# A change to a kernel

A Trainium2 kernel in raw Bass. Each change is traced through the code before it is run; then its result is given, and at the end why.

## The inputs

From the reference program:

~~~python
kernel_name = 'mk_decoder_postln_d4_seqx_r8_d5ea24'
~~~

The reference program's inputs, by name, type and shape:

~~~text
x: float32 [32, 64, 128]
ctx_1024: float32 [32, 64, 128]
mask_1x1xSxS2_bk0: bool [1, 1, 64, 64]
mask_Bx1x1xS2_ik0: int32 [32, 1, 1, 64]
mask_1x1xSxS2_ik0: int32 [1, 1, 64, 64]
L0_attn_wq: float32 [128, 128]
L0_attn_bq: float32 [128]
L0_attn_wk: float32 [128, 128]
L0_attn_bk: float32 [128]
L0_attn_wv: float32 [128, 128]
L0_attn_bv: float32 [128]
L0_attn_wo: float32 [128, 128]
L0_attn_bo: float32 [128]
L0_xattn_Wq_c: float32 [128, 128]
L0_xattn_bq_c: float32 [128]
L0_xattn_Wk_s: float32 [128, 128]
L0_xattn_bk_s: float32 [128]
L0_xattn_Wv_s: float32 [128, 128]
L0_xattn_bv_s: float32 [128]
L0_xattn_Wq_s: float32 [128, 128]
L0_xattn_bq_s: float32 [128]
L0_xattn_Wk_c: float32 [128, 128]
L0_xattn_bk_c: float32 [128]
L0_xattn_Wv_c: float32 [128, 128]
L0_xattn_bv_c: float32 [128]
L0_xattn_Wg: float32 [128, 256]
L0_xattn_bg: float32 [128]
L0_ffn_wqkv: float32 [2, 128, 1536]
L0_ffn_q_scale: float32 [2, 64]
L0_ffn_k_scale: float32 [2, 64]
L0_ffn_wo: float32 [2, 512, 128]
L0_ffn_ln_g: float32 [2, 128]
L0_ffn_ln_b: float32 [2, 128]
L0_ffn_w1: float32 [2, 128, 682]
L0_ffn_b1: float32 [2, 682]
L0_ffn_w2: float32 [2, 341, 128]
L0_ffn_b2: float32 [2, 128]
L1_attn_wq: float32 [1024, 128]
L1_attn_w_kv_down: float32 [64, 128]
L1_attn_w_k_up: float32 [1024, 64]
L1_attn_w_v_up: float32 [1024, 64]
L1_attn_wo: float32 [128, 1024]
L1_xattn_Wq: float32 [128, 128]
L1_xattn_Wk: float32 [128, 128]
L1_xattn_Wv: float32 [128, 128]
L1_xattn_Wo: float32 [128, 128]
L1_xattn_bo: float32 [128]
L1_ffn_Wr: float32 [8, 128]
L1_ffn_br: float32 [8]
L1_ffn_W1: float32 [8, 512, 128]
L1_ffn_b1: float32 [8, 512]
L1_ffn_W2: float32 [8, 128, 512]
L1_ffn_b2: float32 [8, 128]
L2_attn_Wq: float32 [128, 128]
L2_attn_bq: float32 [128]
L2_attn_Wk: float32 [128, 128]
L2_attn_bk: float32 [128]
L2_attn_Wv: float32 [128, 128]
L2_attn_bv: float32 [128]
L2_attn_Wo: float32 [128, 128]
L2_attn_bo: float32 [128]
L2_xattn_Wq: float32 [128, 128]
L2_xattn_bq: float32 [128]
L2_xattn_Wk: float32 [128, 128]
L2_xattn_bk: float32 [128]
L2_xattn_Wv: float32 [128, 128]
L2_xattn_bv: float32 [128]
L2_xattn_Wo: float32 [128, 128]
L2_xattn_bo: float32 [128]
L2_ffn_gate_w: float32 [128, 8]
L2_ffn_gate_b: float32 [8]
L2_ffn_w1: float32 [8, 128, 512]
L2_ffn_b1: float32 [8, 512]
L2_ffn_w2: float32 [8, 512, 128]
L2_ffn_b2: float32 [8, 128]
L3_attn_Wq: float32 [128, 128]
L3_attn_bq: float32 [128]
L3_attn_Wk: float32 [128, 128]
L3_attn_bk: float32 [128]
L3_attn_Wv: float32 [128, 128]
L3_attn_bv: float32 [128]
L3_attn_Wo: float32 [128, 128]
L3_attn_bo: float32 [128]
L3_attn_token_positions: int32 [256]
L3_xattn_Wq: float32 [128, 128]
L3_xattn_bq: float32 [128]
L3_xattn_Wk: float32 [128, 128]
L3_xattn_bk: float32 [128]
L3_xattn_Wv: float32 [128, 128]
L3_xattn_bv: float32 [128]
L3_ffn_kernel: bfloat16 [128, 128]
L3_ffn_input_scale: float32 [1]
L3_ffn_kernel_scale: float32 [1]
L3_ffn_bias: bfloat16 [128]
~~~

## The kernel

This version passes the check below. Parts that the changes do not touch are left out, as marked.

~~~python
from contextlib import ExitStack
import numpy as np
import concourse.bass as bass
from concourse import mybir
F32 = mybir.dt.float32
BF16 = mybir.dt.bfloat16
FP8 = mybir.dt.float8e4
U8 = mybir.dt.uint8
I32 = mybir.dt.int32
ALU = mybir.AluOpType
ACT = mybir.ActivationFunctionType
X_AXIS = mybir.AxisListType.X
ds = bass.ds
P = 128
B, S, D = 32, 64, 128
TILES = B * S // P
SEQS = P // S
STREAMS = (0, 1)
# ... lines 19 to 21 left out
H8, HD8 = 16, 8
# ... lines 23 to 38 left out
PREFIX = {L0_ATTN: "a0", L0_CROSS: "x0", L1_CROSS: "x1", L2_ATTN: "a2", L2_CROSS: "x2", L3_ATTN: "a3", L3_CROSS: "x3"}
# ... lines 40 to 47 left out
FIRES = {
    "x_staged": FINISHED, "x_turned": TILED, "xT_ready": TILED,
    "projected": NARROW + (L0_CROSS,), "rope_biased": ROPED, "rope_scaled": ROPED,
    "qk_ready": NARROW + (L0_CROSS,), "values_ready": ATTN + (L0_CROSS,), "keys_spread": NARROW,
    "scores_ready": ATTN + (L0_CROSS,), "max_ready": ATTN + (L0_CROSS,), "scores_shifted": ATTN + (L0_CROSS,),
    "probs_ready": ATTN + (L0_CROSS,), "probs_turned": ATTN + (L0_CROSS,), "probsT_ready": ATTN + (L0_CROSS,),
    "mixed": ATTN + (L0_CROSS,), "sums_inverted": ATTN + (L0_CROSS,), "heads_normal": ATTN + (L0_CROSS,),
    "heads_turned": HAS_OUT, "headsT_ready": HAS_OUT, "y_ready": tuple(p for p in FINISHED if p != L3_CROSS),
# ... lines 56 to 63 left out
    "v_projected": WIDE + NARROW,
# ... lines 65 to 82 left out
def program(nc, packs, dram, out):
    with ExitStack() as ctx:
# ... lines 85 to 102 left out
        def part(pack, name):
            first, cols = packs[pack][1][name]
            return weights[pack][:, first:first + cols]
        ident = part("const", "ident")
        ones_row = sb("ones_row", [1, P])
# ... lines 108 to 142 left out
        values8 = [sb(f"values8_{s}", [P, H8 // 2, SEQS, 2, HD8 + 1]) for s in STREAMS]
        heads_out = [sb(f"heads_out{s}", [P, D]) for s in STREAMS]
        outT = [sb(f"outT{s}", [P, 2, P]) for s in STREAMS]
# ... lines 146 to 152 left out
        def bank(s, b, lo=0, hi=512):
            return ps[s][:, b, lo:hi]
        def pair(s, b):
            return ps[s][:, b:b + 2, :].rearrange("p a n -> p (a n)")
        signal = {n: sem(n) for n in FIRES}
# ... lines 158 to 181 left out
            def wait(self, name, s, alone=False):
                self.eng.wait_ge(signal[name], at(name, self.ph, self.v, s))
                if alone:
                    self.eng.nop(nofuse=True)
# ... lines 186 to 209 left out
        def mm(o, lhsT, rhs, start=True, stop=True):
            return nc.tensor.matmul(o, lhsT, rhs, start=start, stop=stop, skip_group_check=True)
# ... lines 212 to 222 left out
        def turn_x_pe(t, s):
            t.wait("x_staged", s)
            nc.tensor.transpose(bank(s, 0, 0, P), xs[s][:, :], ident).then_inc(signal["x_turned"], 1)
# ... lines 226 to 234 left out
        def norm_pool(t, s):
            t.wait("ln_var", s)
            nc.gpsimd.tensor_tensor(rstd[s][:, :], var_eps[s][:, :], minus_half[:, 0:1], ALU.pow)\
                .then_inc(signal["ln_rstd"], 1)
        def finish_vector(t, y, dst, ready="y_ready", outer=False, src=None):
# ... lines 240 to 242 left out
        def sum_vector(t, y, dst, ready="y_ready", outer=False, src=None):
# ... lines 244 to 271 left out
        def norm_vector(t, dst):
            for s in STREAMS:
                t.wait("ln_rstd", s)
                nc.vector.tensor_scalar(tile_of(dst, t, s), total[s][:, :],
                                        moments[s][:, 0:1], rstd[s][:, 0:1], ALU.subtract, ALU.mult)\
                    .then_inc(tile_done, 1)
        def softmax_vector(t, heads, streams=STREAMS):
            half = heads // 2
            for s in streams:
                t.wait("scores_ready", s)
                sc = ps[s][:, 2:4, 0:half * S].rearrange("p a (h k) -> p a h k", h=half)
                mx = maxima[s][:, 0:heads].rearrange("p (a h) -> p a h", a=2)
                nc.vector.reduce_max(mx, sc, X_AXIS).then_inc(signal["max_ready"], 1)
                t.wait("max_ready", s)
                nc.vector.tensor_tensor(probs(s)[:, 0:heads * S].rearrange("p (a h k) -> p a h k", a=2, h=half), sc,
                                        mx.unsqueeze(3).broadcast_to([P, 2, half, S]),
                                        ALU.subtract).then_inc(signal["scores_shifted"], 1)
        def exp_scalar(t, heads, scale, streams=STREAMS):
            n = heads * S
            for s in streams:
                t.wait("scores_shifted", s)
                nc.scalar.activation(probs(s)[:, 0:n], probs(s)[:, 0:n], ACT.Exp, scale=scale)\
                    .then_inc(signal["probs_ready"], 1)
        def probsT_scalar(t, heads):
            n = heads * S
            for s in STREAMS:
                t.wait("probs_turned", s)
                nc.scalar.copy(probsT(s)[:, 0:n], pair(s, 2)[:, 0:n]).then_inc(signal["probsT_ready"], 1)
        def turn_probs_pe(t, heads, streams=STREAMS):
            for s in streams:
                t.wait("probs_ready", s)
                for j in range(heads // 2):
                    last = nc.tensor.transpose(pair(s, 2)[:, j * P:(j + 1) * P], probs(s)[:, j * P:(j + 1) * P], ident)
                last.then_inc(signal["probs_turned"], 1)
        def roped(s):
            return big(s, 0)
        def query8(s):
            return big(s, 1, 256).rearrange("p (h b t) -> p h b t", h=2, b=SEQS)
        def key8(s):
            return big(s, 1)[:, 256:384]
        def keys_wide(s):
            return big(s, 2)
        def probs(s):
            return big(s, 5)
        def probsT(s):
            return big(s, 6)
        VAL = H8 // 2 * 4 * (HD8 + 1)
        def has_out(ph):
            return ph != L3_CROSS
        def narrow_pool(pool):
            def run(phases):
                pool.wait_ge(ctx_loaded, 16)
# ... lines 324 to 348 stand in the diff
            def run(phases):
                for ph in phases:
                    pe.wait_ge(loaded[PREFIX[ph]], 16)
                if L2_ATTN in phases:
                    pe.wait_ge(loaded["alibi"], 16)
                def project(t, s):
                    ph, w = t.ph, PREFIX[t.ph]
                    src = cs[s] if ph in GIVEN_CTX else xT[s]
                    kinds = [("wq", xT[s]), ("wk", src)]
                    if ph in ROPED:
                        kinds += [("wq_swapped", xT[s]), ("wk_swapped", src)]
                    for n, (name, rhs) in enumerate(kinds):
                        for half in range(2):
                            for b in range(SEQS):
                                last = mm(ps[s][b * S:(b + 1) * S, 0, n * P + half * S:n * P + (half + 1) * S],
                                          part(w, name)[:, half * S:(half + 1) * S], rhs[:, b * S:(b + 1) * S])
                    last.then_inc(signal["projected"], 1)
                def project_values(t, s):
                    ph, w = t.ph, PREFIX[t.ph]
                    src = cs[s] if ph in GIVEN_CTX else xT[s]
                    for par in range(2):
                        for b in range(SEQS):
                            o = ps[s][par * S:(par + 1) * S, 0, b * S:(b + 1) * S]
                            last = mm(o, src[:, b * S:(b + 1) * S], part(w, "wv")[:, par * S:(par + 1) * S],
                                      stop=has_out(ph))
                            if not has_out(ph):
                                last = mm(o, ones_row[:, 0:S], part("rows", "x3_bv")[:, par * S:(par + 1) * S],
                                          start=False)
                    last.then_inc(signal["v_projected"], 1)
                def score(t, s):
                    ph = t.ph
                    opened = ph != L2_CROSS
                    for half in range(2):
                        if ph == L2_ATTN:
                            for n in range(3):
                                mm(bank(s, 2 + half), ident16[:, :], alibi16[:, n, half * 512:(half + 1) * 512],
                                   start=(n == 0), stop=False)
                        elif opened:
                            table = {L1_CROSS: own16, L3_CROSS: pads_tile[s]}.get(ph, causal16)
                            mm(bank(s, 2 + half), ident16[:, :], table[:, :].unsqueeze(1).broadcast_to([P, 8, S]),
                               stop=False)
                        last = mm(bank(s, 2 + half), query8(s)[:, half, :, :].rearrange("p b t -> p (b t)"),
                                  keys_wide(s)[:, half * 512:(half + 1) * 512], start=not opened)
                    last.then_inc(signal["scores_ready"], 1)
                def mix(t, s):
                    t.wait("values_ready", s)
                    for j in range(H8 // 2):
                        last = mm(bank(s, 1, j * 36, (j + 1) * 36), probsT(s)[:, j * P:(j + 1) * P],
                                  values8[s][:, j, :, :, :].rearrange("p b a d -> p (b a d)"))
                    last.then_inc(signal["mixed"], 1)
                def body(tail, middle, front):
                    for s in STREAMS:
                        if tail:
                            tail.wait("probsT_ready", s)
# ... lines 403 to 433 stand in the diff
                piped3(pe, phases, body)
            return run
        def narrow_scalar(act):
            def run(phases):
                for ph in phases:
                    act.wait_ge(loaded[PREFIX[ph]], 16)
                scale = float(1.0 / np.sqrt(np.float32(HD8)))
                def body(tail, middle, front):
                    if middle:
                        for s in STREAMS:
                            middle.wait("v_projected", s)
                            if tail:
                                tail.wait("mixed", s)
                            for par in range(2):
                                rows = slice(par * S, (par + 1) * S)
                                for b in range(SEQS):
                                    last = nc.scalar.copy(
# ... lines 451 to 456 stand in the diff
                    if tail and has_out(tail.ph):
                        for s in STREAMS:
                            tail.wait("heads_turned", s)
                            if tail.ph == L1_CROSS:
                                nc.scalar.copy(outT[s][:, 0, :], bank(s, 1, VAL, VAL + P))\
                                    .then_inc(signal["headsT_ready"], 1)
                            else:
# ... lines 464 to 470 stand in the diff
        def narrow_vector(dve):
            def run(phases):
                for ph in phases:
                    dve.wait_ge(loaded[PREFIX[ph]], 16)
                def spread_query(s, make):
                    for b in range(SEQS):
                        make(query8(s)[b * S:(b + 1) * S, :, b, :], slice(b * S, (b + 1) * S))
                def queries_and_keys(t, s):
                    ph, w = t.ph, PREFIX[t.ph]
                    def halves(x):
                        return x.rearrange("p (h t) -> p h t", h=2)
                    t.wait("projected", s)
                    if ph in ROPED:
                        n8 = roped(s)[:, 0:512].rearrange("p (n t) -> p n t", n=8)
                        nc.vector.tensor_tensor(n8, bank(s, 0).rearrange("p (n t) -> p n t", n=8),
                                                part(w, "bias").unsqueeze(2).broadcast_to([P, 8, S]), ALU.add)\
                            .then_inc(signal["rope_biased"], 1)
                        t.wait("rope_biased", s)
                        f4 = roped(s)[:, 0:512].rearrange("p (f n t) -> p f n t", f=2, n=4)
                        table = part("const", "rope8").rearrange("p (f t) -> p f t", f=2)
                        nc.vector.tensor_tensor(f4, f4, table.unsqueeze(2).broadcast_to([P, 2, 4, S]), ALU.mult)\
                            .then_inc(signal["rope_scaled"], 1)
                        t.wait("rope_scaled", s)
                        spread_query(s, lambda o, r: nc.vector.tensor_tensor(
                            o, halves(roped(s)[r, 0:128]), halves(roped(s)[r, 256:384]), ALU.add))
                        nc.vector.tensor_tensor(key8(s), roped(s)[:, 128:256], roped(s)[:, 384:512], ALU.add)\
                            .then_inc(signal["qk_ready"], 1)
                    elif ph == L1_CROSS:
                        spread_query(s, lambda o, r: nc.vector.tensor_copy(o, halves(ps[s][r, 0, 0:128])))
                        nc.vector.tensor_copy(key8(s), bank(s, 0, 128, 256)).then_inc(signal["qk_ready"], 1)
                    else:
                        spread_query(s, lambda o, r: nc.vector.tensor_tensor(
                            o, halves(ps[s][r, 0, 0:128]),
                            part(w, "bias")[r, 0:2].unsqueeze(2).broadcast_to([S, 2, S]), ALU.add))
                        nc.vector.tensor_tensor(halves(key8(s)), halves(bank(s, 0, 128, 256)),
                                                part(w, "bias")[:, 2:4].unsqueeze(2).broadcast_to([P, 2, S]), ALU.add)\
                            .then_inc(signal["qk_ready"], 1)
                dve.wait_ge(tile_done, 2 + 16 * phases[0])
                def normal_heads(t, s):
                    t.wait("mixed", s)
                    for b in range(SEQS):
                        rows = slice(b * S, (b + 1) * S)
                        sums = ps[s][rows, 1, 0:VAL].rearrange("p (j b n d) -> p j b n d", j=8, b=SEQS, n=2)
                        last = nc.vector.reciprocal(inv_sum[s][rows, :].rearrange("p (j n) -> p j n", n=2),
                                                    sums[:, :, b, :, HD8])
                    last.then_inc(signal["sums_inverted"], 1)
                    t.wait("sums_inverted", s)
                    for b in range(SEQS):
                        rows = slice(b * S, (b + 1) * S)
                        mix = ps[s][rows, 1, 0:VAL].rearrange("p (j b n d) -> p j b n d", j=8, b=SEQS, n=2)
                        last = nc.vector.tensor_tensor(
                            heads_out[s][rows, :].rearrange("p (j n d) -> p j n d", j=8, n=2),
                            mix[:, :, b, :, 0:HD8],
                            inv_sum[s][rows, :].rearrange("p (j n) -> p j n", n=2).unsqueeze(3)
                            .broadcast_to([S, 8, 2, HD8]), ALU.mult)
                    last.then_inc(signal["heads_normal"], 1)
                def body(tail, middle, front):
                    for s in STREAMS:
                        if tail:
# ... lines 530 to 543 stand in the diff
            return run
        def wide_heads(ph):
            return 16 if ph == L1_ATTN else 8
        def wide_pack(ph):
            return {F0_ATTN: "fa0", F1_ATTN: "fa1", L1_ATTN: "a1"}[ph]
        def key_rotated(s):
            return big(s, 1)
        def rope_swapped(s):
            return big(s, 2)
        def queryT(s):
            return big(s, 3)
        def keyT(s):
            return big(s, 4)
        def mixed_heads(s):
            return probs(s)
        def headsT(s):
            return probsT(s)
        def values64(s):
            return big(s, 7, VALUES64).rearrange("p (b c a d) -> p b c a d", b=SEQS, c=8, a=2)
        def squares(s):
            return keyT(s)
        def shift_kept(s):
            return outT[s][:, 0, :]
        def wide_pool(pool):
            def run(ph):
                src = state if ph in (F0_ATTN, L1_ATTN) else inner
                pool.wait_ge(tile_done, 2 + 16 * ph)
                def both(back, front):
                    if front:
                        for s in STREAMS:
                            if back:
                                back.wait("x_turned", s)
                            stage_pool(front, s, src)
                        for s in STREAMS:
                            front.wait("q_parts", s)
                            nc.gpsimd.tensor_tensor(roped(s), roped(s), rope_swapped(s), ALU.add)\
                                .then_inc(signal["q_rotated"], 1)
                        for s in STREAMS:
                            front.wait("k_parts", s)
                            nc.gpsimd.tensor_tensor(key_rotated(s), key_rotated(s), rope_swapped(s), ALU.add)\
                                .then_inc(signal["k_rotated"], 1)
                    if back:
                        for s in STREAMS:
                            norm_pool(back, s)
                def three(tail, middle, front):
                    if middle:
                        for s in STREAMS:
                            middle.wait("norms_floor", s)
                            nc.gpsimd.tensor_tensor(inv_norm[s][:, :], sq_floor[s][:, :], minus_half[:, :],
# ... lines 593 to 598 left out
                    if middle:
                        for s in STREAMS:
                            middle.wait("xT_ready", s, alone=True)
                            if tail:
                                tail.wait("v_projected", s, alone=True)
# ... lines 604 to 613 left out
        def wide_tensor(pe):
            def run(ph):
# ... lines 616 to 618 left out
                def score(t, s):
# ... lines 620 to 622 left out
                    else:
                        t.wait("values_ready", s)
                    for k in range(2):
                        mm(bank(s, 2 + k, 0, half * S), ident16[:, :],
                           causal16[:, :].unsqueeze(1).broadcast_to([P, half, S]), stop=False)
# ... lines 628 to 635 left out
                    last.then_inc(signal["scores_ready"], 1)
# ... lines 637 to 646 left out
                def project_values(t, s):
                    for par in range(2):
                        for b in range(SEQS):
                            o = pair(s, 0 if ph == L1_ATTN else 2)[par * S:(par + 1) * S, b * half * S:(b + 1) * half * S]
                            wv = part(w, "wv")[:, par * half * S:(par + 1) * half * S]
                            if ph == L1_ATTN:
                                last = mm(o, latentT[s][:, b * S:(b + 1) * S], wv[0:S, :])
                            else:
                                last = mm(o, shift_kept(s)[:, b * S:(b + 1) * S], wv)
                    last.then_inc(signal["v_projected"], 1)
# ... lines 657 to 670 left out
                def output(t, s):
                    t.wait("headsT_ready", s)
                    for j in range(half):
                        last = mm(bank(s, 3, 0, P), headsT(s)[:, j * P:(j + 1) * P],
                                  part(w, "wo")[:, j * D:(j + 1) * D], start=(j == 0), stop=(j == half - 1))
                    last.then_inc(signal["y_ready"], 1)
                def both(back, front):
                    for s in STREAMS:
                        if back:
                            score(back, s)
                        if front:
                            if back:
                                back.wait("values_ready", s)
                            turn_x_pe(front, s)
# ... lines 685 to 713 left out
                    if front:
# ... lines 715 to 718 left out
                        for s in STREAMS:
                            front.wait("kT_ready", s, alone=True)
                            project_values(front, s)
                def three(tail, middle, front):
                    if tail:
# ... lines 724 to 727 left out
                        for s in STREAMS:
                            tail.wait("shift_kept", s, alone=True)
                            tail.wait("qT_ready", s, alone=True)
                            project_values(tail, s)
                        for s in STREAMS:
                            score(tail, s)
                    if front:
                        for s in STREAMS:
                            if middle:
                                middle.wait("unit_ready", s)
                            turn_x_pe(front, s)
# ... lines 739 to 756 left out
        def wide_scalar(act):
            def run(ph):
# ... lines 759 to 764 left out
                def values(t, first):
                    for s in STREAMS:
                        t.wait("v_projected", s)
# ... lines 768 to 772 left out
                        last.then_inc(signal["values_ready"], 1)
                def heads_turned(t):
                    for s in STREAMS:
                        t.wait("heads_turned", s)
                        nc.scalar.copy(headsT(s)[:, 0:half * P], pair(s, 2)[:, 0:half * P])\
                            .then_inc(signal["headsT_ready"], 1)
                def both(back, front):
# ... lines 780 to 785 left out
                    if back:
                        exp_scalar(back, heads, 0.125)
# ... lines 788 to 800 left out
                def three(tail, middle, front):
# ... lines 802 to 809 left out
                    if tail:
                        exp_scalar(tail, heads, 8.0)
# ... lines 812 to 825 left out
        def wide_vector(dve):
            def run(ph):
                heads = wide_heads(ph)
                tables = {F0_ATTN: rope_f[0], F1_ATTN: rope_f[1]}.get(ph)
                tables = part("const", "rope64") if tables is None else tables[:, :]
                tables = tables.rearrange("p (f n d) -> p f n d", f=2, n=2)
                def rotate(x, straight, swapped):
                    def table(f, lo, hi):
                        return tables[:, f, :, lo:hi].unsqueeze(2).broadcast_to([P, 2, 8, hi - lo])
                    nc.vector.tensor_tensor(straight, x, table(0, 0, 64), ALU.mult)
                    nc.vector.tensor_tensor(swapped[:, :, :, 0:32], x[:, :, :, 32:64], table(1, 0, 32), ALU.mult)
                    return nc.vector.tensor_tensor(swapped[:, :, :, 32:64], x[:, :, :, 0:32], table(1, 32, 64), ALU.mult)
                def blocks(x):
                    return x.rearrange("p (n h d) -> p n h d", n=2, h=8)
                def units(t):
# ... lines 841 to 847 left out
                    for s in STREAMS:
                        t.wait("norms_inv", s)
                        nc.vector.tensor_tensor(key_rotated(s).rearrange("p (h d) -> p h d", h=16),
                                                pair(s, 0).rearrange("p (h d) -> p h d", h=16),
                                                inv_norm[s][:, :].unsqueeze(2).broadcast_to([P, 16, 64]),
                                                ALU.mult).then_inc(signal["unit_ready"], 1)
# ... lines 854 to 869 left out
                def normal_heads(t):
                    for s in STREAMS:
                        t.wait("mixed", s)
                        t.wait("sums_inverted", s)
                        nc.vector.tensor_tensor(
                            mixed_heads(s)[:, 0:heads * 64].rearrange("p (h d) -> p h d", h=heads),
                            pair(s, 2)[:, 0:heads * 64].rearrange("p (h d) -> p h d", h=heads),
                            inv_sum[s][:, 0:heads].unsqueeze(2).broadcast_to([P, heads, 64]), ALU.mult)\
# ... lines 878 to 928 left out
        def glu_pool(pool):
            def run(ph):
                pool.wait_ge(tile_done, 2 + 16 * ph)
                def body(back, front):
# ... lines 933 to 941 left out
                    if back and ph == F1_GLU:
                        for s in STREAMS:
                            norm_pool(back, s)
                piped(pool, ph, body)
            return run
        def glu_tensor(pe):
            def run(ph):
                w = glu_pack(ph)
                pe.wait_ge(loaded[w], 16)
                def body(back, front):
                    for s in STREAMS:
# ... lines 953 to 960 left out
                        if front:
                            turn_x_pe(front, s)
# ... lines 963 to 967 left out
                    if back:
                        for s in STREAMS:
# ... lines 970 to 974 left out
                            mm(bank(s, 3, 0, P), ones_row[:, :], part("rows", w + "_b2"), start=False)\
                                .then_inc(signal["y_ready"], 1)
# ... lines 977 to 983 left out
        def glu_scalar(act):
            def run(ph):
                w = glu_pack(ph)
                act.wait_ge(loaded[w], 16)
                def body(back, front):
# ... lines 989 to 998 left out
                    if front:
                        for s in STREAMS:
                            front.wait("hn_turned", s)
                            nc.scalar.activation(xT[s][:, :], bank(s, 0, 2 * P, 3 * P), ACT.Identity,
                                                 bias=part(w, "ln")[:, 1:2], scale=part(w, "ln")[:, 0:1])\
# ... lines 1004 to 1006 left out
        def glu_vector(dve):
            def run(ph):
# ... lines 1009 to 1011 left out
                def gated(t):
                    for s in STREAMS:
                        t.wait("gelu_ready", s)
                        for n, k in enumerate(HCH):
                            last = nc.vector.scalar_tensor_tensor(
                                out=gated_out(s)[0:k, n * P:(n + 1) * P], in0=ps[s][0:k, 2, n * P:(n + 1) * P],
                                scalar=part(w, "b1")[0:k, n:n + 1], in1=gelu_out(s)[0:k, n * P:(n + 1) * P],
                                op0=ALU.add, op1=ALU.mult)
                        last.then_inc(signal["gated_ready"], 1)
                def normal(t):
# ... lines 1022 to 1031 left out
                    for s in STREAMS:
                        t.wait("h_rstd", s)
                        nc.vector.tensor_scalar(normal_h(s)[:, :], bank(s, 0, P, 2 * P), h_moments[s][:, 0:1],
                                                h_rstd[s][:, 0:1], ALU.subtract, ALU.mult)\
# ... lines 1036 to 1056 left out
        def cross0_pool(pool):
            def run(ph):
                pool.wait_ge(ctx_loaded, 16)
                pool.wait_ge(tile_done, 2 + 16 * ph)
                def body(back, front):
# ... lines 1062 to 1066 left out
                    if back:
                        for s in STREAMS:
                            norm_pool(back, s)
                piped(pool, ph, body)
            return run
        def cross0_tensor(pe):
            def run(ph):
                pe.wait_ge(loaded["x0"], 16)
                def project(t, s):
# ... lines 1076 to 1079 left out
                    for way, (name, src) in enumerate((("wv_s", cs[s]), ("wv_c", xT[s]))):
                        for b in range(SEQS):
                            o = ps[s][way * S:(way + 1) * S, 0, (1 + b) * P:(2 + b) * P]
                            mm(o, src[:, b * S:(b + 1) * S], part("x0", name), stop=False)
                            last = mm(o, ones_row[:, 0:S], part("rows", "x0_b" + name[1:]), start=False)
                    last.then_inc(signal["projected"], 1)
                def body(back, front):
                    if back:
                        for s in STREAMS:
                            back.wait_last(s)
                            back.wait("qk_ready", s)
# ... lines 1091 to 1095 left out
                            last.then_inc(signal["scores_ready"], 1)
                    if front:
                        for s in STREAMS:
                            if back:
                                back.wait("values_ready", s)
                            turn_x_pe(front, s)
                        for s in STREAMS:
                            project(front, s)
                    if back:
# ... lines 1105 to 1123 left out
                        for s in STREAMS:
                            back.wait("headsT_ready", s)
                            for way in range(2):
                                mm(bank(s, 2, 2 * P, 3 * P), outT[s][:, way, :], part("x0", f"wg{way}"),
                                   start=(way == 0), stop=False)
                            mm(bank(s, 2, 2 * P, 3 * P), ones_row[:, :], part("rows", "x0_bg"), start=False)\
                                .then_inc(signal["y_ready"], 1)
                piped(pe, ph, body)
            return run
        def cross0_scalar(act):
            def run(ph):
                def body(back, front):
# ... lines 1136 to 1138 left out
                    if back:
                        for s in STREAMS:
                            back.wait("scores_shifted", s)
                            nc.scalar.activation(both_probs(s), both_probs(s), ACT.Exp, scale=float(D) ** -0.5)\
# ... lines 1143 to 1146 left out
                        for s in STREAMS:
                            back.wait("heads_turned", s)
                            nc.scalar.copy(outT[s][:, :, :].rearrange("p w t -> p (w t)"), bank(s, 3, 2 * P, 4 * P))\
                                .then_inc(signal["headsT_ready"], 1)
                    if front:
                        for s in STREAMS:
# ... lines 1153 to 1155 left out
                            nc.scalar.copy(both_values(s), bank(s, 0, P, 3 * P)).then_inc(signal["values_ready"], 1)
                    if back:
                        for s in STREAMS:
                            back.wait("y_ready", s)
                            nc.scalar.activation(gate[s][:, :], bank(s, 2, 2 * P, 3 * P), ACT.Exp, scale=-1.0)\
# ... lines 1161 to 1163 left out
        def cross0_vector(dve):
            def run(ph):
                dve.wait_ge(loaded["x0"], 16)
                dve.wait_ge(tile_done, 2 + 16 * ph)
                def softmax(t):
                    for s in STREAMS:
                        t.wait("scores_ready", s)
# ... lines 1171 to 1173 left out
                        nc.vector.tensor_tensor(both_probs(s).rearrange("p (w k) -> p w k", w=2), sc,
                                                maxima[s][:, 0:2].unsqueeze(2).broadcast_to([P, 2, S]),
# ... lines 1176 to 1183 left out
                def mix_paths(t):
                    for s in STREAMS:
                        t.wait("mixed", s)
                        t.wait("sums_inverted", s)
                        nc.vector.tensor_tensor(both_mixed(s).rearrange("p (w d) -> p w d", w=2),
                                                ps[s][:, 2:4, P:2 * P],
                                                inv_sum[s][:, 0:2].unsqueeze(2).broadcast_to([P, 2, D]), ALU.mult)\
# ... lines 1191 to 1202 left out
                    for s in STREAMS:
                        t.wait("gate_ready", s)
                        t.wait("paths_diff", s)
                        nc.vector.tensor_tensor(heads_out[s][:, :], heads_out[s][:, :], gate[s][:, :], ALU.mult)\
# ... lines 1207 to 1211 left out
                def body(back, front):
                    if back:
                        softmax(back)
                    if front:
                        for s in STREAMS:
                            front.wait("projected", s)
                            nc.vector.tensor_tensor(both_qk(s).rearrange("p (n t) -> p n t", n=4),
                                                    bank(s, 1).rearrange("p (n t) -> p n t", n=4),
                                                    part("x0", "bias").unsqueeze(2).broadcast_to([P, 4, P]), ALU.add)\
                                .then_inc(signal["qk_ready"], 1)
# ... lines 1222 to 1251 left out
        def group_norm_vector(dve, use, g):
# ... lines 1253 to 1264 left out
            for tt in range(4):
                nc.vector.tensor_scalar(state[:, ds(g * 4 + tt, 1), :].rearrange("p a n -> p (a n)"),
                                        g_acc[:, tt * D:(tt + 1) * D], g_moments[:, 2 * tt:2 * tt + 1],
                                        g_rstd[:, tt:tt + 1], ALU.subtract, ALU.mult).then_inc(tile_done, 1)
        def group_turn_tensor(pe, use, g, pack, bias):
# ... lines 1270 to 1274 left out
            for tt in range(4):
                o = bank(1, 3, tt * EXP, (tt + 1) * EXP)
                mm(o, g_xT[:, tt * P:(tt + 1) * P], part(pack, "wr"), stop=False)
                last = mm(o, ones_row[:, :], part("rows", bias), start=False)
# ... lines 1279 to 1338 left out
        def moe1_vector(ph):
# ... lines 1340 to 1342 left out
            def wide4(x):
                return x.unsqueeze(2).broadcast_to([P, 4, EXP])
            with dve.Fori(0, GROUPS) as g:
# ... lines 1346 to 1351 left out
                nc.vector.tensor_tensor(four(g_eq), four(g_eq), part("const", "falling").unsqueeze(1)
                                        .broadcast_to([P, 4, EXP]), ALU.mult).then_inc(gs["g_rank"], 1)
# ... lines 1354 to 1361 left out
                for e in range(EXP):
# ... lines 1363 to 1365 left out
                    for tt in range(4):
                        cols = slice(tt * D, (tt + 1) * D)
                        last = nc.vector.scalar_tensor_tensor(
                            out=g_acc[:, cols], in0=bank(1, e % 2)[:, cols],
                            scalar=g_onehot[:, tt * EXP + e:tt * EXP + e + 1], in1=g_acc[:, cols],
                            op0=ALU.mult, op1=ALU.add)
# ... lines 1372 to 1388 left out
        def moe2_pool(ph):
# ... lines 1390 to 1402 left out
            def body(t):
                for s in STREAMS:
                    stage_pool(t, s, state)
                for s in STREAMS:
                    norm_pool(t, s)
            turns(pool, ph, body)
        def moe2_tensor(ph):
# ... lines 1410 to 1419 left out
            for t in range(TILES - 1):
                last = mm(count[:, (t + 1) * EXP:], ones16, onehot16[:, t * EXP:(t + 1) * EXP].unsqueeze(1)
                          .broadcast_to([P, TILES - 1 - t, EXP]), start=False)
# ... lines 1423 to 1444 left out
            for e in range(EXP):
# ... lines 1446 to 1452 left out
                mm(o, ones_row[:, 0:CAP], part("m2rows", "b2")[:, e * D:(e + 1) * D], start=False)\
                    .then_inc(cm["c_down"], 1)
            pe.wait_ge(cm["c_out"], 1)
            def body(t):
# ... lines 1457 to 1462 left out
                for s in STREAMS:
# ... lines 1464 to 1467 left out
                    last.then_inc(signal["y_ready"], 1)
# ... lines 1469 to 1494 left out
        def moe2_vector(ph):
# ... lines 1496 to 1503 left out
            def spread(x):
                return x.unsqueeze(2).broadcast_to([P, TILES, EXP])
            def make_dispatch(tile, s, count, chosen):
                nc.vector.tensor_tensor(at_slot[s], part("const", "slot"),
                                        slot_all[:, ds(tile, 1)].broadcast_to([P, CAP]), ALU.is_equal)\
                    .then_inc(cm["c_slot"], 1)
                dve.wait_ge(cm["c_slot"], count)
                return nc.vector.tensor_tensor(
                    dispatch[s].rearrange("p (e c) -> p e c", e=EXP),
                    chosen[:, ds(tile * EXP, EXP)].unsqueeze(2).broadcast_to([P, EXP, CAP]),
                    at_slot[s].unsqueeze(1).broadcast_to([P, EXP, CAP]), ALU.mult)
# ... lines 1515 to 1521 left out
            nc.vector.tensor_copy(upto16, part("const", "upto"))
# ... lines 1523 to 1528 left out
            then(nc.vector.tensor_tensor(tiled(probs_all), tiled(probs_all), spread(inv_all), ALU.mult))
            then(nc.vector.reduce_max(best_all, tiled(probs_all), X_AXIS))
            then(nc.vector.tensor_tensor(tiled(rank_all), tiled(probs_all), spread(best_all), ALU.is_equal))
            then(nc.vector.tensor_tensor(tiled(rank_all), tiled(rank_all), part("const", "falling").unsqueeze(1)
                                         .broadcast_to([P, TILES, EXP]), ALU.mult))
# ... lines 1534 to 1536 left out
            nc.vector.tensor_tensor(tiled(weighted_all), tiled(onehot_all), spread(best_all), ALU.mult)
            dve.wait_ge(cm["c_counts"], 1)
            then(nc.vector.tensor_tensor(count_all, bank(0, 2, 0, NT8), onehot_all, ALU.mult))
# ... lines 1540 to 1590 left out
        def fp8_vector(ph):
            dve = vector_engine
            per_group = 13
            def rounded(n, src, scale, dst, then):
                small8, large8, large, mask = q_small8[:, 0:n], q_large8[:, 0:n], q_large[:, 0:n], q_mask[:, 0:n]
                x, size, bad = q_in[:, 0:n], q_abs[:, 0:n], q_bad[:, 0:n]
                then(nc.vector.tensor_scalar(x, src, scale, None, ALU.mult), alone=True)
                nc.vector.tensor_scalar(large8, x, 0.5, None, ALU.mult, saturate=False)
                nc.vector.tensor_tensor(size, x, x, ALU.mult)
# ... lines 1600 to 1603 left out
                then(nc.vector.tensor_scalar(large, large8, 2.0, None, ALU.mult))
                then(nc.vector.tensor_tensor(size, large, large, ALU.mult))
                then(nc.vector.tensor_scalar(bad, size, 480.0 ** 2, 3e38, ALU.is_ge, ALU.mult))
                then(nc.vector.tensor_scalar(bad, bad, 10.0, None, ALU.mult))
# ... lines 1608 to 1616 left out
            once(nc.vector.tensor_tensor(scale_both, scale8[:, 0:1], scale8[:, 1:2], ALU.mult))
            once(nc.vector.reciprocal(inv8, scale8))
            rounded(P, w16, inv8[:, 1:2], q_w, once)
            with dve.Fori(0, GROUPS) as g:
# ... lines 1621 to 1632 left out
                then(nc.vector.tensor_scalar(y16, bank(0, 1), scale_both[:, 0:1], None, ALU.mult))
                then(nc.vector.tensor_tensor(sum16.rearrange("p (t d) -> p t d", t=4),
                                             y16.rearrange("p (t d) -> p t d", t=4),
                                             bias8.unsqueeze(1).broadcast_to([P, 4, D]), ALU.add))
# ... lines 1637 to 1642 left out
        def _(sp):
            sp.dma_start(weights["const"][:, :], packs["const"][0]).then_inc(loaded["const"], 16)
# ... lines 1645 to 1649 left out
            sp.dma_start(own_u8[:, :], dram["own"].unsqueeze(0).broadcast_to([SEQS, S, S])).then_inc(masks_loaded, 16)
            sp.dma_start(mask_int[:, :], dram["seq"].unsqueeze(0).broadcast_to([SEQS, S, S])).then_inc(masks_loaded, 16)
# ... lines 1652 to 1688 left out
        def _(pe):
            pe.wait_ge(loaded["const"], 16)
# ... lines 1691 to 1704 left out
        def _(dve):
            dve.wait_ge(loaded["const"], 16)
            dve.wait_ge(loaded["scales"], 16)
            dve.wait_ge(masks_loaded, 4 * 16)
            nc.vector.memset(ones_row[:, :], 1.0)
# ... lines 1710 to 1715 left out
            for l in range(2):
                nc.vector.tensor_tensor(rope_f[l][:, :], part("const", "rope_xpos"),
                                        weights["scales"][:, l * 256:(l + 1) * 256], ALU.mult)
            nc.vector.tensor_scalar(own16[:, :], own_u8[:, :], 0.0, OFF, ALU.is_equal, ALU.mult)
            nc.vector.tensor_scalar(seq_add[:, :], mask_int[:, :], 0.0, OFF, ALU.is_equal, ALU.mult)
            nc.vector.tensor_scalar(pads16[:, :, :], pads_int, 0.0, OFF, ALU.is_equal, ALU.mult)
            nc.vector.tensor_copy(causal16[:, :], part("const", "causal")).then_inc(setup_done, 1)
            dve.wait_ge(setup_done, 1)
            nc.vector.tensor_tensor(pads16[:, :, :], pads16[:, :, :],
                                    seq_add[:, :].unsqueeze(1).broadcast_to([P, TILES, S]), ALU.min)
# ... lines 1726 to 1743 left out
def rope64_table(xpos):
# ... lines 1745 to 1749 left out
    scale = 1.0
    if xpos:
        base = (half + 0.4 * 64) / (1.4 * 64)
        scale = np.tile(base[None, :] ** ((t - S // 2) / 32.0)[:, None], (1, 2))
    return np.concatenate([cos * scale, cos / scale, sin * scale, sin / scale], axis=1).astype(np.float32)
def alibi_table():
    slopes = (2.0 ** -0.5) ** np.arange(1, H8 + 1)
    diff = np.arange(S)[None, :] - (np.arange(P) % S)[:, None]
    full = slopes[None, :, None] * diff[:, None, :] * np.sqrt(HD8)
    rest = full.reshape(P, H8 * S).astype(np.float32)
# ... lines 1760 to 1764 left out
    future = np.broadcast_to((diff > 0)[:, None, :], (P, H8, S)).reshape(P, H8 * S)
    parts[0] = np.where(future, np.float32(NEG), parts[0]).astype(np.float32)
    return np.concatenate(parts, axis=1)
def constants():
    p = np.arange(P)
    causal = np.where(np.arange(S)[None, :] <= (p % S)[:, None], 0.0, NEG).astype(np.float32)
    own_head = (((p // HD8) % 8)[:, None] == np.arange(8)[None, :]).astype(np.float32)
    return {"ident": np.eye(P, dtype=np.float32), "causal": causal, "own_head": own_head, "rope8": rope8_table(),
# ... lines 1773 to 1785 left out
def layout(i):
    swap = np.arange(D) ^ 1
    def narrow(wq, wk, wv, wo=None, bq=None, bk=None, bv=None, rope=False):
        out = {"wq": wq.T, "wk": wk.T, "wv": by_parity(wv.T, H8, HD8)}
        if wo is not None:
            out["wo"] = wo.T
# ... lines 1792 to 1801 left out
    packs = {"const": constants()}
    packs["a0"] = narrow(*named("L0_attn_", "wq wk wv wo bq bk bv"), rope=True)
    x0 = {n: i["L0_xattn_" + n] for n in ("Wq_c", "Wk_s", "Wv_s", "Wq_s", "Wk_c", "Wv_c", "Wg")}
    packs["rows"] = {"a0_bo": i["L0_attn_bo"], "x0_bv_s": i["L0_xattn_bv_s"], "x0_bv_c": i["L0_xattn_bv_c"],
                     "x0_bg": i["L0_xattn_bg"], "fg0_b2": i["L0_ffn_b2"][0], "fg1_b2": i["L0_ffn_b2"][1],
                     "x1_bo": i["L1_xattn_bo"], "a2_bo": i["L2_attn_bo"], "x2_bo": i["L2_xattn_bo"],
                     "a3_bo": i["L3_attn_bo"], "x3_bv": by_parity(i["L3_xattn_bv"][None], H8, HD8)[0],
# ... lines 1809 to 1819 left out
    for l in range(2):
        wqkv, wo = i["L0_ffn_wqkv"][l], i["L0_ffn_wo"][l]
        packs[f"fa{l}"] = {"wqk": wqkv[:, :1024], "wv": by_parity(by_parity(wqkv[:, 1024:], 8, 64), 8, 64),
                           "wo": chunked(by_parity(wo.T, 8, 64).T)}
# ... lines 1824 to 1829 left out
    packs["a1"] = {"wqk": i["L1_attn_wq"].T, "down": i["L1_attn_w_kv_down"].T,
                   "k_up": rows_to(i["L1_attn_w_k_up"].T, P), "wv": rows_to(by_parity(by_parity(i["L1_attn_w_v_up"].T, 16, 64), 16, 64), P),
                   "wo": chunked(by_parity(i["L1_attn_wo"], 16, 64).T)}
# ... lines 1833 to 1860 left out
        for part, a in parts.items():
# ... lines 1862 to 1879 left out
~~~

## The check

Each version is built for the chip and then run in the instruction-level simulator with its race detector on. The run must end, and the outputs must be finite and agree with the reference within bounds. A version can fail by a data race, a semaphore race, a deadlock, NaN or inf, wrong values, a read of memory that it has not written, or a refusal by the build. The simulator fills memory that was never written with NaN and refuses most reads of bytes that still belong to an earlier tile. The race detector takes semaphore waits and drains, with what follows from them, as order. Queue order serves between TensorE's matmuls and transposes, except in the row-tile case below; on another engine it does not order a compute instruction's write after an earlier compute instruction's read, whatever the distance. It also counts as data races, when nothing orders them, two engines on one PSUM bank and 32-partition quadrant, reads included; two matmuls from different row tiles of one tiling mode into one bank and quadrant; and two Pool instructions in which different Q7 cores both read or both write the same 16 partitions, the cores being counted from each operand's start partition. A wait on an engine's compute instruction covers its earlier compute instructions. Most reads of SBUF or PSUM bytes last written under another tensor's name are refused, padding included.

## Change 1, to the kernel above

~~~diff
--- before.py
+++ after.py
@@ -324,25 +324,27 @@
                 pool.wait_ge(tile_done, 2 + 16 * phases[0])
                 for s in STREAMS:
                     nc.gpsimd.memset(big(s, 1, 256), 0.0)
+                def spread_keys(t, s):
+                    t.wait("qk_ready", s)
+                    nc.gpsimd.tensor_tensor(
+                        keys_wide(s).rearrange("p (a h t) -> p a h t", a=2, h=8),
+                        key8(s).rearrange("p (a t) -> p a t", a=2).unsqueeze(2).broadcast_to([P, 2, 8, S]),
+                        part("const", "own_head").unsqueeze(1).unsqueeze(3).broadcast_to([P, 2, 8, S]),
+                        ALU.mult).then_inc(signal["keys_spread"], 1)
                 def body(tail, middle, front):
                     if front:
                         for s in STREAMS:
                             if middle:
-                                middle.wait("v_projected", s)
+                                middle.wait("scores_ready", s)
                             if front.ph != phases[0]:
                                 front.wait_phase_before(s)
                             stage_pool(front, s, state, context=front.ph in GIVEN_CTX)
-                    if tail:
-                        for s in STREAMS:
-                            norm_pool(tail, s)
-                    if front:
-                        for s in STREAMS:
-                            front.wait("qk_ready", s)
-                            nc.gpsimd.tensor_tensor(
-                                keys_wide(s).rearrange("p (a h t) -> p a h t", a=2, h=8),
-                                key8(s).rearrange("p (a t) -> p a t", a=2).unsqueeze(2).broadcast_to([P, 2, 8, S]),
-                                part("const", "own_head").unsqueeze(1).unsqueeze(3).broadcast_to([P, 2, 8, S]),
-                                ALU.mult).then_inc(signal["keys_spread"], 1)
+                    for s in STREAMS:
+                        if front:
+                            spread_keys(front, s)
+                        if s == 0 and tail:
+                            for o in STREAMS:
+                                norm_pool(tail, o)
                 piped3(pool, phases, body)
             return run
         def narrow_tensor(pe):
@@ -403,31 +405,29 @@
                             mix(tail, s)
                         if middle:
                             middle.wait("keys_spread", s)
+                            project_values(middle, s)
                             score(middle, s)
-                    if middle:
-                        for s in STREAMS:
-                            project_values(middle, s)
-                    for s in STREAMS:
+                    for s in STREAMS:
+                        if front:
+                            if middle:
+                                middle.wait("values_ready", s)
+                            turn_x_pe(front, s)
                         if tail and has_out(tail.ph):
                             tail.wait("heads_normal", s)
                             nc.tensor.transpose(bank(s, 1, VAL, VAL + P), heads_out[s][:, :], ident)\
                                 .then_inc(signal["heads_turned"], 1)
-                        if front:
-                            if middle:
-                                middle.wait("values_ready", s)
-                            turn_x_pe(front, s)
-                    if tail and has_out(tail.ph):
-                        for s in STREAMS:
-                            tail.wait("headsT_ready", s)
-                            mm(bank(s, 1, 0, P), outT[s][:, 0, :], part(PREFIX[tail.ph], "wo"), stop=False)
-                            mm(bank(s, 1, 0, P), ones_row[:, :], part("rows", PREFIX[tail.ph] + "_bo"), start=False)\
-                                .then_inc(signal["y_ready"], 1)
                     for s in STREAMS:
                         if front:
                             front.wait("xT_ready", s)
                             project(front, s)
                         if middle:
                             turn_probs_pe(middle, H8, streams=(s,))
+                        if s == 0 and tail and has_out(tail.ph):
+                            for o in STREAMS:
+                                tail.wait("headsT_ready", o)
+                                mm(bank(o, 1, 0, P), outT[o][:, 0, :], part(PREFIX[tail.ph], "wo"), stop=False)
+                                mm(bank(o, 1, 0, P), ones_row[:, :], part("rows", PREFIX[tail.ph] + "_bo"),
+                                   start=False).then_inc(signal["y_ready"], 1)
                     if tail:
                         for s in STREAMS:
                             tail.wait("res_sum" if has_out(tail.ph) else "heads_normal", s)
@@ -451,6 +451,8 @@
                                         values8[s][rows, :, b, par, 0:HD8],
                                         ps[s][rows, 0, b * S:(b + 1) * S].rearrange("p (j d) -> p j d", j=8))
                             last.then_inc(signal["values_ready"], 1)
+                    if middle:
+                        exp_scalar(middle, H8, scale, streams=(0,))
                     if front:
                         for s in STREAMS:
                             turn_x_act(front, s, False)
@@ -464,7 +466,7 @@
                                 nc.scalar.activation(outT[s][:, 0, :], bank(s, 1, VAL, VAL + P), ACT.Identity,
                                                      bias=part(PREFIX[tail.ph], "bv")[:, 0:1]).then_inc(signal["headsT_ready"], 1)
                     if middle:
-                        exp_scalar(middle, H8, scale)
+                        exp_scalar(middle, H8, scale, streams=(1,))
                         probsT_scalar(middle, H8)
                 piped3(act, phases, body)
             return run
@@ -530,14 +532,15 @@
                             normal_heads(tail, s)
                         if middle:
                             softmax_vector(middle, H8, streams=(s,))
+                    if front:
+                        queries_and_keys(front, 0)
                     if tail:
                         if tail.ph == L3_CROSS:
                             sum_vector(tail, lambda s: heads_out[s][:, :], state, ready="heads_normal")
                         else:
                             sum_vector(tail, lambda s: bank(s, 1, 0, P), state)
                     if front:
-                        for s in STREAMS:
-                            queries_and_keys(front, s)
+                        queries_and_keys(front, 1)
                     if tail:
                         norm_vector(tail, state)
                 piped3(dve, phases, body)
~~~

### Trace

1. Hunks in order.
 - Pool: `spread_keys` becomes a helper. The staging guard changes from `v_projected` to `scores_ready` (touches `xs[s]`, and `cs[s]` by context). Order becomes stage 0, stage 1, spread 0, norms of both streams, spread 1.
 - PE, first loop: `project_values(middle, s)` moves before `score(middle, s)`, inside the per-stream loop (bank 0; `v_projected`).
 - PE, second loop: `turn_x_pe` (bank 0) now precedes the heads transpose (bank 1, columns 144 to 272).
 - PE, third loop: the y matmuls (bank 1, columns 0 to 128) move behind stream 0's `project` and `turn_probs_pe`.
 - Scalar: `exp_scalar` splits; stream 0 runs before `turn_x_act`, stream 1 after the heads copies (`probs(s)`).
 - Vector: `queries_and_keys(front, 0)` moves before `sum_vector(tail)`; stream 1 stays after it.

2. Staging guard. Does `scores_ready` of the middle still cover every reader of `xs[s]` and `cs[s]`? The readers are `turn_x_pe` and `project` of that tile, one body earlier on PE, and `project_values(middle, s)`. PE now issues `project_values(middle, s)` then `score(middle, s)`, whose last matmul carries `scores_ready`. The Trainium skill states that matmuls start and complete in program order, and by the check's rule a wait on an engine's compute instruction covers its earlier compute instructions. So `middle.wait("scores_ready", s)` covers the value matmuls of that stream. Stream 1's readers are covered by the wait of s=1. In body 0 there is no middle and no earlier tile in the run. The guard holds. `FIRES` lists `scores_ready` for `ATTN + (L0_CROSS,)`; `softmax_vector` already waits on it for every middle of these phases.

3. `project_values` earlier: who still reads bank 0 of s? Its contents are the `projected` queries and keys of the middle tile, read by Vector in `queries_and_keys`. The last read there precedes or carries `.then_inc(signal["qk_ready"], 1)`; in roped phases the bank read is `rope_biased`, earlier still. Pool's `t.wait("qk_ready", s)` precedes `keys_spread`, and PE has `middle.wait("keys_spread", s)` just before `project_values`. Closed by that line. Its source `xT[s]` is overwritten by `turn_x_act(front, s)` on Scalar, after Scalar's `middle.wait("v_projected", s)`.
 Accumulation bits: each output block starts with `start=True`, and in L3_CROSS the `start=False` bias follows at once, so no other start intervenes. Scores go to banks 2 and 3. `ones_row` and `src` both start at partition 0, so the row tile starts are the same.

4. `score` follows in banks 2 and 3. Old readers there are Scalar's `probsT` copy of the previous tile. PE's `tail.wait("probsT_ready", s)` covers it, since this tail was the previous body's middle.

5. `turn_x_pe(front, s)` before the heads transpose. It writes bank 0 columns 0 to 128. Scalar reads the projected values there; `middle.wait("values_ready", s)` stands before it. The transpose into bank 1 waits `heads_normal`, so Vector's reads of the mix are over. The two use different banks, so swapping them raises no collision.

6. y matmuls. They write bank 1 of stream o, whose turned heads Scalar copies. `tail.wait("headsT_ready", o)` ends that read. Vector then reads after `y_ready`. PE's later work in the body is `project(front, 1)` (bank 0) and `turn_probs_pe(middle, s=1)` (bank 2). Next body's mix into bank 1 comes after `tail.wait("res_sum" ...)`. No open access.

7. Scalar's early exp. `probs(0)` is written by Vector's shift; `t.wait("scores_shifted", s)` precedes the in-place exp. `probs_ready` still rises stream 0 then stream 1, from one engine, so the count meanings do not change. `turn_probs_pe` writes bank 2 after `probs_ready`, by which time Vector has left banks 2 and 3.

8. Vector's early `queries_and_keys(front, 0)`. It overwrites `query8(0)` and `key8(0)`. Readers: `score(middle, 0)` on PE and `spread_keys(middle, 0)` on Pool. Vector ran `softmax_vector(middle, ...)` for both streams first, with `t.wait("scores_ready", s)`; the score followed `keys_spread`. Both readers are ordered. `roped(0)` is also rewritten: its earlier Vector reads led to `qk_ready`, then `keys_spread`, then `scores_ready`, which Vector has waited on, so the write after read does not rest on queue order. Pool's new `keys_wide(0)` follows `qk_ready`, hence also the old score.

9. `sum_vector` has moved later relative to stream 0's queries. Its body is mostly left out. It and `norm_vector` use `total`, `moments`, `var_eps`, `rstd`; the printed queries use `big(s, 0)` and `big(s, 1)`. Overwriting `total[s]` after the previous `norm_vector` read: with an output projection, `heads_normal`, then `heads_turned`, `headsT_ready`, `y_ready` leads back to Vector, and that `heads_normal` comes after the previous norm. In L3_CROSS the sum waits `heads_normal` directly. Neither chain changed. Any scratch inside `sum_vector` is unprinted.

10. Could the new interleaving deadlock? Full body with front, middle and tail:
 - PE: mix 0, values 0, score 0, mix 1, values 1, score 1. Needs come from the previous body (`probsT_ready`, `values_ready` of the tail, `keys_spread`).
 - Vector: heads 0, softmax 0, heads 1, softmax 1, needing only those.
 - Scalar: values for both streams, then exp 0 on `scores_shifted` 0, available.
 - Pool: stages after `scores_ready`, available; `wait_phase_before` concerns the preceding phase, eight turns per phase, whose same tile was the tail six bodies earlier.
 - PE: turn x 0, heads transpose 0, then stream 1, needing `values_ready`, `x_staged`, `heads_normal`, all supplied.
 - Scalar: `turn_x_act` for both streams, giving `xT_ready`; then the heads copies on `heads_turned`, giving `headsT_ready`.
 - PE: project 0, probs turn 0 (exp 0 is done), y for both.
 - Vector: queries 0 on `projected` 0; Pool then spreads 0. Vector sums on `y_ready`; Pool norms on `ln_var`.
 - Scalar: exp 1 needs only softmax 1; then `probsT` 0 and 1.
 - PE: project 1, probs turn 1, then the wait on `res_sum`. Vector: queries 1, norm on `ln_rstd`, which Pool issued before spread 1.
 No cycle appears.

11. Edge bodies. Body 0 has front only: Pool stages and spreads; PE turns and projects. Body 1 adds a middle with no tail; banks 1 to 3 have no earlier user in this run. In the last body only tail exists: Pool's loop at s=0 still calls `norm_pool` for both streams, and not again at s=1. With L3_CROSS as tail, `has_out` is false and the y block and the transposes are skipped, with `heads_normal` waited at the end.

12. Pool neighbours: `norm_pool` and the spreads all start at partition 0, so the same Q7 core owns the same 16 partitions throughout. `rstd[o]` is rewritten after `ln_var`, which Vector gives after the previous norm. No Pool operand is in PSUM.

13. Remaining buffers. `values8[s]` is rewritten after `tail.wait("mixed", s)`. `probsT(s)` is rewritten after `probs_turned`, and the mix that reads it is earlier on PE. `outT[s]` is rewritten after a `heads_turned` later on PE than the old y. The arithmetic and operands are unchanged, so values stay the same.

14. Weighing: no fault found. The riskiest new access is `project_values(middle, s)` overwriting bank 0 early; `middle.wait("keys_spread", s)` closes it. The next is the weaker-looking `scores_ready` staging guard, closed by the score now following the value matmuls on PE. What remains open is unprinted scratch in `sum_vector`. The forecast is a pass.

Verdict before the run: it passes the check (chance of passing: 90 in 100).

### Result

The version passed the check.

## Why change 1 passed

A near version failed with a data race:

~~~text
RaceCondition: Single-core race (core 0)
WRITE(pads_tile0) without proper synchronization with prior op READ(pads_tile0) which is PE instruction #8473, but this WRITE is only synchronized with PE instructions through #8470.
Prior Instruction I-5215 :  PE Matmult out=[dt.float32@ps0_set+1536:[[2048, 128], [1, 512]]] in=[dt.bfloat16@pads_tile0_set:[[64, 128], [0, 8], [1, 64]], dt.bfloat16@ident16_set:[[128, 128], [1, 128]]] start_tensor_calc=True stop_tensor_calc=False tile_size=(128, 128) tile_position=(0, 0) 
Current Instruction I-1099 :  PL TensorCopy out=[dt.bfloat16@pads_tile0_set:[[64, 128], [1, 64]]] in=[dt.bfloat16@pads16_set+128:[[1024, 128], [1, 64]]] 
~~~

From that version to this one:

~~~diff
--- before.py
+++ after.py
@@ -336,5 +336,5 @@
                         for s in STREAMS:
                             if middle:
-                                middle.wait("v_projected", s)
+                                middle.wait("scores_ready", s)
                             if front.ph != phases[0]:
                                 front.wait_phase_before(s)
~~~

The place most easily broken is Pool's staging guard. In L3_CROSS, `score` reads `pads_tile[s]` as its mask table, and Pool refills that tile for the front. In the kernel before the change all scores were issued before `project_values`, so `middle.wait("v_projected", s)` covered the mask reads. The change puts `project_values(middle, s)` ahead of `score(middle, s)`, so that wait would end too early. `middle.wait("scores_ready", s)` mends this: the increment sits on the last matmul of `score`. By the check's rule a wait on an engine's compute instruction covers its earlier compute instructions, and the Trainium skill's TensorE page has matmuls complete in program order. The value matmuls of the stream are covered as well.

The near version differs only in that line. Its message names the pair: Pool's copy into `pads_tile0` from `pads16_set+128`, which is tile 2 at 64 per tile, against a PE read with output at `ps0_set+1536`, bank 3. After the values, `score` issues mask and score for bank 2, then the mask for bank 3. That likely makes #8470 the last value matmul and #8473 the third matmul after it, the number in the message. The deciding rule comes from the message and the check.

On a chip. No chip run of this version is shown, and a pass in the simulator leaves that open.

The trace in hindsight. The forecast was right. Step 2 holds the deciding wait: `scores_ready` sits on the last matmul of `score`, behind the mask reads as well as the value matmuls, and closes the guard. Its question was limited to `xs[s]` and `cs[s]`, so the buffer that the near run raced on was never named, although `score` prints `L3_CROSS: pads_tile[s]`.

Step 1 is false by omission in "touches `xs[s]`, and `cs[s]` by context": the message shows that Pool's copy into `pads_tile0` is also ordered by this guard. Step 1 also misplaces the heads transpose at "columns 144 to 272": with `H8, HD8 = 16, 8`, `VAL` is 8 * 4 * 9 = 288, so it writes columns 288 to 416 of bank 1. Steps 6 and 7 give `turn_probs_pe` only bank 2, but its eight transposes of 128 columns fill banks 2 and 3. Neither slip changes the forecast, since the transpose stays in bank 1 clear of the mix, and step 7 has Vector out of both banks by then. The counts of eight turns per phase and six bodies hold.

Step 2 took staging's writes from the left-out `stage_pool`, and step 9 left unprinted scratch in `sum_vector` open; the pass settles that doubt for the check.

To carry over. When work on one engine is reordered, take each wait on a signal of the moved work and list every buffer its waiter overwrites, mask tables included. Check that the signal now sits behind the last read of each.
